# A change to a kernel

A Trainium2 kernel in raw Bass. Each change is traced through the code before it is run; then its result is given, and at the end why.

## The inputs

From the reference program:

~~~python
kernel_name = 'mk_gnn_resnorm_d2_gnn_r16_fe69d6'
_drawn_inputs = setup_inputs
def setup_inputs(seed: int=0):
    np.random.seed(seed)
    _w = jnp.asarray
    def _rec_inputs():
        import jax
        import jax.numpy as jnp
        _gk = jax.random.key(seed)
        x = -0.0004402 + 1 * jax.random.normal(jax.random.fold_in(_gk, 1), (6250, 16), jnp.float32)
        src = jax.random.randint(jax.random.fold_in(_gk, 2), (200000,), 0, 6250, jnp.int32)
        dst = jax.random.randint(jax.random.fold_in(_gk, 3), (200000,), 0, 6250, jnp.int32)
        _o = jnp.argsort(dst, stable=True)
        src = src[_o]
        dst = dst[_o]
        edge_attr_16 = -3.57403e-05 + 0.999761 * jax.random.normal(jax.random.fold_in(_gk, 12), (200000, 16), jnp.float32)
        return (x, src, dst, edge_attr_16)
    x, src, dst, edge_attr_16 = _rec_inputs()
    def _L0_gnn_setup():
        import jax, jax.numpy as jnp
        import numpy as np
        N_NODES = 1875
        N_EDGES = 18750
        IN_FEATS = 16
        OUT_FEATS = 16
        EDGE_DIM = 16
        key = jax.random.key(seed)
        ks = jax.random.split(key, 8)
        feat = jax.random.normal(ks[0], (N_NODES, IN_FEATS), dtype=jnp.float32)
        efeat = jax.random.normal(ks[1], (N_EDGES, EDGE_DIM), dtype=jnp.float32)
        W_msg = jax.random.normal(ks[2], (EDGE_DIM, IN_FEATS * OUT_FEATS), dtype=jnp.float32) * 0.1
        b_msg = jnp.zeros((IN_FEATS * OUT_FEATS,), dtype=jnp.float32)
        W_attn = jax.random.normal(ks[3], (EDGE_DIM, IN_FEATS * OUT_FEATS), dtype=jnp.float32) * 0.1
        b_attn = jnp.zeros((IN_FEATS * OUT_FEATS,), dtype=jnp.float32)
        src = jax.random.randint(ks[4], (N_EDGES,), 0, N_NODES, dtype=jnp.int32)
        dst = jax.random.randint(ks[5], (N_EDGES,), 0, N_NODES, dtype=jnp.int32)
        return {'feat': feat, 'efeat': efeat, 'W_msg': W_msg, 'b_msg': b_msg, 'W_attn': W_attn, 'b_attn': b_attn, 'src': src, 'dst': dst}
    _L0_gnn_all = _L0_gnn_setup()
    _L0_gnn_in = {k: v for k, v in _L0_gnn_all.items() if k in ('W_msg', 'b_msg', 'W_attn', 'b_attn')}
    del _L0_gnn_all
    def _L1_gnn_setup():
        import jax, jax.numpy as jnp
        import numpy as np
        N_NODES = 6250
        N_EDGES = 200000
        D_FEAT = 16
        key = jax.random.key(seed)
        k1, k2, k3 = jax.random.split(key, 3)
        x = jax.random.normal(k1, (N_NODES, D_FEAT), dtype=jnp.float32)
        edge_index = jax.random.randint(k2, (2, N_EDGES), 0, N_NODES, dtype=jnp.int64)
        edge_attr = jax.random.normal(k3, (N_EDGES, D_FEAT), dtype=jnp.float32)
        return {'x': x, 'edge_index': edge_index, 'edge_attr': edge_attr}
    _L1_gnn_all = _L1_gnn_setup()
    _L1_gnn_in = {k: v for k, v in _L1_gnn_all.items() if k in ()}
    del _L1_gnn_all
    return {'x': x, 'src': src, 'dst': dst, 'edge_attr_16': edge_attr_16, 'L0_gnn_W_msg': _L0_gnn_in['W_msg'], 'L0_gnn_b_msg': _L0_gnn_in['b_msg'], 'L0_gnn_W_attn': _L0_gnn_in['W_attn'], 'L0_gnn_b_attn': _L0_gnn_in['b_attn']}
def setup_inputs(seed=0):
    import zlib
    import numpy as np
    out = dict(_drawn_inputs(seed))
    spreads = {'L0_gnn_b_msg': (0.0, 0.1), 'L0_gnn_b_attn': (0.0, 0.1)}
    factors = {}
    for name, (base, spread) in spreads.items():
        noise = np.random.default_rng([zlib.crc32(name.encode()), seed]).standard_normal(out[name].shape)
        drawn = base * np.exp(spread * noise) if base else spread * noise
        out[name] = jnp.asarray(drawn.astype(out[name].dtype))
    for name, factor in factors.items():
        out[name] = (out[name] * factor).astype(out[name].dtype)
    return out
~~~

## The kernel

This version passes the check below. Parts that the changes do not touch are left out, as marked.

~~~python
import concourse.bass as bass
from concourse import mybir
from contextlib import ExitStack
import math
N = 6250
E = 200000
L = 8
NC = 49
NP = 128 * NC
EB = 512
NB = 391
EC = 1563
# ... lines 13 to 17 left out
ARENA = 47878
RC = 240
# ... lines 20 to 31 left out
def plan(upto):
    done, t = [-5, -1], 0
    while len(done) < NQ:
        if upto(t + 1) >= min(CH * (len(done) + 1), EC):
            done.append(t)
        else:
            t += 1
# ... lines 39 to 46 stand in the diff
NBT = NB + 5
FAKE = 32 * (NP - N)
# ... lines 49 to 55 stand in the diff
GRP, FIRST, LAST = [], [], []
for k in range(NC):
    FIRST.append(len(GRP))
    for a, n in enumerate(sizes(DEG[k])):
        GRP.append((k, sum(sizes(DEG[k])[:a]), n, a))
    LAST.append(len(GRP) - 1)
NGR = len(GRP)
PAIR, FROM = [], []
for g in range(NGR):
    FROM.append(len(PAIR))
    PAIR += [(g, 2 * x) for x in range(GRP[g][2] // 2)]
FROM.append(len(PAIR))
RING = 66
AT, OLD, at, held = [], [], 0, []
for g in range(NGR):
    n = GRP[g][2]
    if at + n > RING:
        at = 0
    over = [h for h, lo, m in held if lo < at + n and at < lo + m]
    held = [(h, lo, m) for h, lo, m in held if h not in over] + [(g, at, n)]
    AT.append(at)
    OLD.append(max(over) if over else None)
    at += n
STEPS, MADE, USED, p, c = [], {}, {}, 0, 0
while c < NGR:
    i = len(STEPS)
    cons = c if MADE.get(LAST[GRP[c][0]], i) < i else None
    spare = cons is not None and p < NGR and i % 12 == 6 and c + 1 < NGR and p > LAST[GRP[c + 1][0]]
    prod = p if not spare and p < NGR and (OLD[p] is None or USED.get(OLD[p], i) <= i - 2) else None
    STEPS.append((prod, cons))
    if prod is not None:
        MADE[p] = i
        p += 1
# ... lines 89 to 95 stand in the diff
    k, n = GRP[g][0], GRP[g][2]
    if at + n > FR:
        at = 0
    over = [h for h, lo, m in held if lo < at + n and at < lo + m] + [LAST[k - 4]] * (k >= 4)
    held = [(h, lo, m) for h, lo, m in held if h not in over] + [(g, at, n)]
    FAT.append(at)
    FOLD.append(max(over) if over else None)
    at += n
SEGS = [[g] for g in range(LAST[0] + 1)]
for g in range(LAST[0] + 1, NGR):
    if GRP[g][0] < NC - 1 and g > FIRST[GRP[g][0]] and FAT[g] > FAT[g - 1]:
# ... lines 107 to 109 left out
HMS = [x + 1 for x, seg in enumerate(SEGS) for g in seg]
FINS = {USED[LAST[k]]: k for k in range(NC)}
NST = len(STEPS) + 4
def gnn_kernel(nc, xt, dst, src, ea, es, wc, cst, cst2, out):
    f32, bf16, i32 = mybir.dt.float32, mybir.dt.bfloat16, mybir.dt.int32
    ALU, ACT, AX = mybir.AluOpType, mybir.ActivationFunctionType, mybir.AxisListType
    RECD = nc.dram_tensor("rec_d", [EP, RW], i32, kind="Internal").ap()
# ... lines 117 to 126 left out
    with ctx:
        def sb(name, shape, dt=f32):
            return ctx.enter_context(nc.sbuf_tensor(name, shape, dt))
        def sem(name):
            return ctx.enter_context(nc.semaphore(name))
        AR = sb("AR", [128, ARENA])
        def arena(lowest=0):
            used = [lowest]
            def take(shape, dt=f32):
                size = math.prod(shape[1:])
                words = size // 2 if dt == bf16 else size
                lo = used[0]
                used[0] += words + words % 2
                assert used[0] <= ARENA, used[0]
                x = AR[0:shape[0], lo:lo + words]
                x = x if dt == f32 else x.bitcast(dt)
                dims = "abcd"[:len(shape) - 1]
                if len(shape) > 2:
                    x = x.rearrange(f"p ({' '.join(dims)}) -> p {' '.join(dims)}", **dict(zip(dims, shape[1:])))
# ... lines 146 to 160 stand in the diff
        FB = prep([128, NB])
        JK = prep([128, 512])
        WF = prep([17, 512])
        WD = prep([17, 512])
        FLW = prep([1, 512], bf16)
        WH = prep([17, 3, 512], bf16)
        WSQ = prep([17, 512])
        XL = prep([125, 800])
        BK = prep([128, EB])
# ... lines 170 to 190 stand in the diff
        IDN, TRI, E127 = CS[:, 0:128], CS[:, 128:256], CS[:, 256:257]
        NVAL, RID, IO8 = CS[:, 257:307], CS[:, 307:547], CS[:, 547:555]
        SENT, ONE = CS[0:1, 555:557], CS[0:1, 557:685]
        IOTA, CAPB = CS[:, 692:820], CS[:, 820 + LOB:820 + LOB + HB]
        IDB = sb("IDB", [128, 128], bf16)
        BC = sb("BC", [128, 50])
        QF = sb("QF", [128, 50])
        QI = sb("QI", [128, 50], i32)
        EM = gen([128, 3, L * 512])
        BF = RH.rearrange("p c v k -> p (c v k)")[:, 0:4096].rearrange("p (b e) -> p b e", b=8)
        CB = sb("CB", [128, 50])
        SS = sb("SS", [128, 50])
        DG = sb("DG", [128, NC])
        T1 = gen([128, NC])
        TI = gen([128, NC], i32)
        TJ = gen([128, NC], i32)
# ... lines 207 to 210 left out
        TOT = sb("TOT", [1, 1], i32)
        SI = gen([128, NC], i32)
        GI = gen([128, NC], i32)
# ... lines 214 to 216 left out
        GJ = gen([128, NC], i32)
        GK = gen([128, NC], i32)
# ... lines 219 to 285 left out
        xoff = [0, 17 * DEG[0], 17 * (DEG[0] + DEG[1])]
        XE = reg([128, 17 * (DEG[0] + DEG[1] + DEG[2])], i32)
# ... lines 288 to 299 left out
        DEGR = reg([128, NC])
        POS = reg([128, NC])
        NODE = reg([128, NC], i32)
# ... lines 303 to 311 left out
        CNTB = sb("CNTB", [128, HB])
        LASTP = sb("LASTP", [128, HB + 1])
        VIO = sb("VIO", [128, 1])
        PW = ctx.enter_context(nc.psum_tensor("PW", [128, 4, 512], f32))
        PTB = ctx.enter_context(nc.psum_tensor("PTB", [128, L * 128], bf16))
        PX = ctx.enter_context(nc.psum_tensor("PX", [128, 3, 512], f32))
        PMB = PX[:, 0, :]
# ... lines 319 to 328 left out
        S = {n: sem(n) for n in names}
# ... lines 330 to 338 left out
        d_xe = [sem(f"d_xe{i}") for i in range(3)]
        d_ea = [sem(f"d_ea{i}") for i in range(2)]
        d_h0 = [sem(f"d_h0_{a}") for a in range(LAST[0] + 1)]
        d_hl = [sem(f"d_hl{a}") for a in range(LAST[NC - 1] - FIRST[NC - 1] + 1)]
# ... lines 343 to 355 left out
        def hg_sem(g):
            k, j0, n, a = GRP[g]
            return d_h0[a] if k == 0 else d_hl[a] if k == NC - 1 else d_h[k % 4]
        def hg_count(g):
            k, j0, n, a = GRP[g]
            if k in (0, NC - 1):
                return 16 * min(n, CAPS[k] - j0)
            return 16 * sum(CAPS[x] for x in range(1, k + 1) if x % 4 == k % 4)
        def em(g, lo=0, hi=None):
            hi = GRP[g][2] if hi is None else hi
            return EMR[:, 512 * (AT[g] + lo):512 * (AT[g] + hi)]
        def feat(g, lo=0, hi=None):
            k, j0, n, a = GRP[g]
            hi = n if hi is None else hi
            return HGF[:, 16 * (FAT[g] + lo):16 * (FAT[g] + hi)]
        def edge(k):
            lo = xoff[k % 3]
            return XE[:, lo:lo + 17 * DEG[k]].bitcast(f32).rearrange("p (j w) -> p j w", w=17)[:, :, 1:17]
        def part(k, lo, hi):
            return XP[:, roff[k % 2]:roff[k % 2] + DEG[k], lo:hi]
        def upper(x):
            return x.bitcast(bf16)[:, :, 1::2]
        def twice(x):
            return x.unsqueeze(2).broadcast_to([128, x.shape[1], 2, 16])
        block = ctx.enter_context(nc.Block())
        @block.sync
        def _(sp):
            sp.dma_start(FI[:, :], dst.rearrange("(b e) -> e b", e=EB)[0:1, 1:1 + NB],
                         allow_slow_non_contiguous=True).then_inc(S["d_f"], 16)
            sp.dma_start(CS[:, :], cst).then_inc(S["d_cs"], 16)
            sp.dma_start(WF[:, :], wc).then_inc(S["d_w"], 16)
            sp.dma_start(XL[:, :], xt[0:N, :].rearrange("(p c) w -> p (c w)", p=125)).then_inc(S["d_x"], 16)
            sp.dma_start(CS2[:, :], cst2).then_inc(S["d_c2"], 16)
            def features(q):
                n = min(QE, EC - QE * q)
# ... lines 391 to 396 stand in the diff
            sp.wait_ge(S["g_m"], 2)
            for k, part in enumerate((0, 0, 0, 1, 1, 2)):
                sp.dma_start(WS[16 * k:16 * k + 16, :], WH[0:16, part, :]).then_inc(S["d_w2"], 16)
# ... lines 400 to 405 left out
            def regular():
                sp.wait_ge(S["d_y"], 16 * NC)
                sp.dma_start(XNN, xt[0:NP, :].rearrange("(p c) k -> p c k", c=NC)).then_inc(S["d_xn"], 16)
# ... lines 409 to 413 left out
                sp.dma_start(out[127 * NC:N, :].unsqueeze(0), YB[127:128, 0:N - 127 * NC, :]).then_inc(S["d_out"], 16)
                sp.wait_ge(S["d_out"], 48)
            def general():
# ... lines 417 to 427 left out
                def record(q):
# ... lines 429 to 431 left out
                    sp.dma_start(RECD[o:o + 128 * n, :].rearrange("(p c) w -> p c w", p=128),
                                 RB[:, q % 2, 0:n, :].bitcast(i32))\
# ... lines 434 to 444 left out
                sp.dma_start(XN[:, :, :], xt[0:NP, :].rearrange("(p c) k -> p c k", c=NC)).then_inc(S["d_xn"], 16)
# ... lines 446 to 448 left out
                def mask(t):
# ... lines 450 to 452 left out
                    sp.dma_start(MK[:, t % 3, :], MKD[t:t + 1, :].broadcast_to([128, MW])).then_inc(d_mk[t % 3], 16)
# ... lines 454 to 464 left out
                def masks(t, nt, pace):
# ... lines 466 to 478 left out
                    if t == 6:
                        sp.wait_ge(S["d_fl"], 64)
                        for h in range(2):
                            for k in range(2):
                                sp.dma_start(FLG2[:, k, h, :], FLD[k:k + 1, :].broadcast_to([128, RC])).then_inc(S["d_fg"], 16)
                    if t == 8:
                        sp.dma_start(tiles[:, NS:RC, :], DI[:, :].unsqueeze(1).broadcast_to([128, RC - NS, DW])).then_inc(S["d_ini"], 16)
# ... lines 486 to 503 left out
                sp.dma_start(out[127 * NC:N, :].unsqueeze(0), Y2[127:128, 0:N - 127 * NC, :]).then_inc(S["d_out"], 16)
# ... lines 505 to 507 left out
        def _(g):
            g.memset(FLW[:, :], 0.0).then_inc(S["g_m"], 1)
            g.wait_ge(S["g_m"], 1)
            flv = FLW[:, :].rearrange("p (i a o) -> p i a o", a=2, o=16)
            g.memset(flv[:, :, 0, :], PADS).then_inc(S["g_m"], 1)
            g.memset(ONES[:, :], 1.0).then_inc(S["g_m"], 1)
            g.memset(LASTP[:, 0:1], 0.0).then_inc(S["g_m"], 1)
            g.wait_ge(S["g_m"], 4)
            g.memset(LT[96:99, :, :], 1.0).then_inc(S["g_m"], 1)
            g.wait_ge(S["g_m"], 5)
            g.memset(HGF[:, :], 0.0).then_inc(S["g_m"], 1)
            g.memset(NRM[:, :], 0.0).then_inc(S["g_m"], 1)
            g.memset(RAW[:, :], 0.0).then_inc(S["g_m"], 1)
            dv = dst.rearrange("(b e) -> b e", e=EB)
            g.wait_ge(S["v_q0"], 1)
            g.indirect_dma_start(BK[:, :], None, dv, bass.IndirectOffsetOnAxis(ap=QI[:, 0:1], axis=0)).then_inc(S["d_b0"], 16)
# ... lines 524 to 532 stand in the diff
                        g.wait_ge(S["v_sa"], k - 2)
                        g.wait_ge(S["a_p"], 4 * (k - 3) + 3)
                        for h in range(FIRST[k - 3], LAST[k - 3] + 1):
                            g.wait_ge(hg_sem(h), hg_count(h))
                    lo = xoff[k % 3]
# ... lines 538 to 564 stand in the diff
                for k in range(NC - 5, NC):
                    results(k)
            def general():
                for c in range(50):
# ... lines 569 to 571 left out
                    g.indirect_dma_start(BF[:, c % 8, :], None, dv,
                                         bass.IndirectOffsetOnAxis(ap=QI[:, c:c + 1], axis=0)).then_inc(d_bl[c % 8], 16)
# ... lines 574 to 584 left out
                def feats(c0, c1):
                    for c in range(c0, c1):
# ... lines 587 to 589 left out
                        g.indirect_dma_start(RB[:, q % 2, c % CH, 48:64], None, xt,
                                             bass.IndirectOffsetOnAxis(ap=SR[:, c:c + 1], axis=0)).then_inc(d_hg[q % 2], 16)
# ... lines 592 to 594 left out
                for c in range(NC):
                    g.indirect_dma_start(RTD, bass.IndirectOffsetOnAxis(ap=SI[:, c:c + 1], axis=0), NV[:, c, :], None,
# ... lines 597 to 603 left out
                g.dma_start(NIDD[0:1].unsqueeze(0), SENT[:, 0:1]).then_inc(S["d_s1"], 16)
                g.dma_start(NIDD[NR + 1:NR + 2].unsqueeze(0), SENT[:, 1:2]).then_inc(S["d_s1"], 16)
# ... lines 606 to 618 left out
                def rows(t, cover):
# ... lines 620 to 626 left out
                    g.indirect_dma_start(REC[:, t % 4, :].bitcast(i32), None, RECD,
                                         bass.IndirectOffsetOnAxis(ap=E0[:, t:t + 1], axis=0)).then_inc(d_rec[t % 4], 16)
# ... lines 629 to 639 left out
                for c in range(NC):
# ... lines 641 to 644 left out
                    g.indirect_dma_start(DTT[:, q % 2, c % GC, :], None, DTD,
                                         bass.IndirectOffsetOnAxis(ap=GI[:, c:c + 1], axis=0)).then_inc(d_dt[q % 2], 16)
            fork(g, regular, general)
        @block.scalar
        def _(a):
# ... lines 650 to 653 left out
            a.activation(WSQ[:, :], WF[:, :], ACT.Square).then_inc(S["a_sq"], 1)
            a.wait_ge(S["d_x"], 16)
            a.activation(XL[:, :], XL[:, :], ACT.Square).then_inc(S["a_sq"], 1)
            def squares(q):
                n = min(QE, EC - QE * q)
# ... lines 659 to 665 stand in the diff
                    c = BY_ACT[x]
                    if x >= 2:
                        a.wait_ge(S["a_c"], x - 1)
                    at = WLO + 32 * c - HALF[c]
                    a.activation(JKA[:, x % 2, 0:2 * HALF[c]], WRUN[:, at:at + 2 * HALF[c]], ACT.Sign, bias=NB05[:, c:c + 1],
                                 accum_out=RAW[:, c:c + 1]).then_inc(S["a_c"], 1)
            squares(0)
# ... lines 673 to 681 stand in the diff
                def evac(g):
                    n = GRP[g][2]
                    a.wait_ge(S["p_T"], g + 1)
# ... lines 685 to 687 left out
                def sums(k):
                    a.wait_ge(S["p_g"], LAST[k] + 1)
# ... lines 690 to 695 left out
                def weights(g):
                    k, j0, n, x = GRP[g]
# ... lines 698 to 700 left out
                def first(k):
                    d = DEG[k]
                    a.wait_ge(S["v_ev"], k + 1)
                    if k >= 2:
                        a.wait_ge(S["p_T"], LAST[k - 2] + 1)
                    a.activation(part(k, 99, 100)[:, 1:d, :], VLD[:, 1:d].unsqueeze(2), ACT.Relu, bias=1.0, scale=-1.0).then_inc(S["a_p"], 1)
# ... lines 707 to 710 left out
                def second(k):
                    a.wait_ge(S["v_x1"], k + 1)
                    if k >= 2:
                        a.wait_ge(S["p_T"], LAST[k - 2] + 1)
                    a.activation(part(k, 0, 96).rearrange("p j (x w) -> p j x w", x=2)[:, :, :, 16:32], twice(upper(RM[:, 0:DEG[k], :])),
                                 ACT.Copy).then_inc(S["a_p"], 1)
                a.wait_ge(S["g_m"], 6)
# ... lines 718 to 721 left out
                for i in range(NST + 1):
# ... lines 723 to 730 left out
                    if c is not None:
                        x, w, shift = weights(c)
                        a.wait_ge(S["v_M"], GRP[c][0] + 1)
# ... lines 734 to 749 left out
            def general():
# ... lines 751 to 805 left out
                a.activation(FXS[:, :, :], PW[0:120, :, :].rearrange("p (h b) w -> p h (b w)", h=2)[:, :, 0:DW], ACT.Copy)\
# ... lines 807 to 823 left out
        def _(pe):
            pe.wait_ge(S["d_cs"], 16)
            pe.wait_ge(S["v_p"], 1)
            pe.matmul(PMB[:, 0:NB], ONE, FF[:, :], start=True, stop=True).then_inc(S["p_f"], 1)
            pe.wait_ge(S["g_m"], 7)
            pe.wait_ge(S["a_sq"], 1)
            pe.matmul(PDR, ONES[0:17, :], WSQ[:, :], start=True, stop=True).then_inc(S["p_c"], 1)
            pe.wait_ge(S["v_id"], 1)
            for q in range(NQE):
# ... lines 833 to 844 stand in the diff
                    for z in range(4):
                        i = pe.matmul(PX[0:1, 2, 128 * z:128 * z + 128], NRM[:, 4 + z:5 + z], IDN, start=True, stop=True)
                    i.then_inc(S["p_v"], 1)
# ... lines 848 to 854 stand in the diff
                pe.wait_ge(S["d_w2"], 160)
                pe.wait_ge(S["v_id"], 1)
                def T(g):
                    k, j0, n, a = GRP[g]
# ... lines 859 to 862 left out
                    for j in range(n):
                        i = pe.transpose(PTB[0:K, 128 * j:128 * j + 128], part(k, 0, K)[:, j0 + j, :], IDB[:, :])
                    i.then_inc(S["p_T"], 1)
                def W(g, x):
# ... lines 867 to 871 left out
                    for j in range(2):
                        lo = 128 * (PAIR[s][1] + j)
                        i = pe.matmul(PAIRS[s % 2][:, j, :], LT[:, g % 3, lo:lo + 128], WS[:, :], start=True, stop=True)
                    i.then_inc(S["p_W"], 1)
                def gsum(g, lo, hi):
                    k, j0, n, a = GRP[g]
                    for j in range(lo, min(hi, n)):
# ... lines 879 to 886 left out
                        i = pe.matmul(PDR, IDN, x, start=(a == 0 and j == 0),
                                      stop=(g == LAST[k] and j == n - 1))
# ... lines 889 to 894 left out
                for i in range(NST):
# ... lines 896 to 898 left out
                    ahead = [(p, x) for x in range(2, GRP[p][2] // 2)] if p is not None else []
# ... lines 900 to 907 left out
            def general():
                pe.wait_ge(S["v_srch"], 1)
                pe.wait_ge(S["v_p"], 3)
                pe.matmul(PMB[:, 0:1], TRI, INC[:, NC - 1:NC], start=True, stop=True).then_inc(S["p_o"], 1)
                pe.wait_ge(S["v_p"], 4)
                pe.transpose(PMB[0:4, 0:128], F4[:, :, RC - 1], IDN).then_inc(S["p_x"], 1)
                pe.wait_ge(S["v_p"], 5)
                pe.transpose(PMB[:, 0:4], CX[:, 0:128], CS[0:4, 0:4]).then_inc(S["p_y"], 1)
# ... lines 916 to 957 left out
                def products(t, nt, pace):
# ... lines 959 to 965 left out
                    if t < nt:
                        pe.wait_ge(S["v_rmax"], t + 1)
                        pe.transpose(PMB[:, 0:128], MX[:, 0:128], IDN)
                        pe.transpose(PMB[:, 128:256], MX[:, 128:256], IDN).then_inc(S["p_mT"], 1)
# ... lines 970 to 974 left out
                    if t < nt:
                        pe.wait_ge(S["v_scan"], 2 * t + 2)
                        pe.transpose(PMB[:, 256:384], MT[:, t % 2, 0:128], IDN)
                        pe.transpose(PMB[:, 384:512], MT[:, t % 2, 128:256], IDN).then_inc(S["p_MB"], 1)
# ... lines 979 to 991 left out
                for h in range(2):
                    for c in range(5):
                        for k in range(2):
                            to = PMB[:, RC * (1 - k) + 120 * h:RC * (1 - k) + 120 * h + 120] if c == 4 else \
                                PW[:, c // 2 + 2 * (1 - k), RC * (c % 2) + 120 * h:RC * (c % 2) + 120 * h + 120]
# ... lines 997 to 999 left out
                for h in range(2):
                    for c in range(5):
                        of = (SCR[12], SCR[13], SCR[14])[c // 2]
                        at = (RC * (c % 2) if c < 4 else 0) + 120 * h
                        i = pe.transpose(PW[0:120, 2 * h + c // 4, 128 * (c % 4):128 * (c % 4) + 128], of[:, at:at + 120], IDN)
# ... lines 1005 to 1007 left out
        def _(v):
            chain = [0]
            lk = ctx.enter_context(nc.semaphore("v_link"))
            def link(i):
                chain[0] += 1
                i.then_inc(lk, 1)
                v.wait_ge(lk, chain[0])
# ... lines 1015 to 1017 left out
            v.tensor_copy(IDB[:, :], IDN).then_inc(S["v_id"], 1)
            v.wait_ge(S["p_f"], 1)
            link(v.tensor_scalar(JK[:, 0:NB], PMB[:, 0:NB], NVAL[:, 0:1], None, ALU.is_lt, ALU.add, accum_out=BC[:, 0:1]))
            v.tensor_copy(QI[:, 0:1], BC[:, 0:1]).then_inc(S["v_q0"], 1)
            v.tensor_copy(FB[:, :], PMB[:, 0:NB])
            v.wait_ge(S["a_w"], 1)
            v.tensor_tensor(WD[:, :], WF[:, :], WH[:, 0, :], ALU.subtract).then_inc(S["v_w"], 1)
            v.wait_ge(S["d_b0"], 16)
# ... lines 1026 to 1031 stand in the diff
            v.wait_ge(S["p_c"], 1)
            v.tensor_reduce(WID[:, 2:3], PX[0:1, 2, :], AX.X, ALU.max)
            v.wait_ge(S["a_sq"], 2)
            link(v.tensor_reduce(NRM[0:125, 5:6], XL[:, :], AX.X, ALU.max))
            v.wait_ge(S["d_c2"], 16)
            v.wait_ge(S["d_wr"], 16)
            for x, c in enumerate(BY_DVE):
                if x >= 2:
                    v.wait_ge(S["v_c"], x - 1)
                at = WLO + 32 * c - HALF[c]
                v.tensor_scalar((JK, JK2)[x % 2][:, 0:2 * HALF[c]], WRUN[:, at:at + 2 * HALF[c]], NVAL[:, c:c + 1], None,
                                ALU.is_lt, ALU.add, accum_out=RAW[:, c:c + 1]).then_inc(S["v_c"], 1)
            v.wait_ge(S["v_c"], len(BY_DVE))
            v.wait_ge(S["a_c"], len(BY_ACT))
            link(v.tensor_tensor(RAT[:, :], RAW[:, :], SCL, ALU.mult))
# ... lines 1047 to 1058 stand in the diff
            link(v.tensor_tensor(RAT[:, :], RAT[:, :], WWC, ALU.is_ge))
# ... lines 1060 to 1067 stand in the diff
            link(v.tensor_copy(JK[:, 0:HB], total))
            link(v.tensor_tensor_scan(SUF[:, :][:, ::-1], JK[:, 0:HB][:, ::-1], JK[:, 0:HB][:, ::-1], 0.0, ALU.add, ALU.max))
# ... lines 1070 to 1076 stand in the diff
            link(v.tensor_scalar(KI[:, :], KI[:, :], 7, None, ALU.logical_shift_right))
            link(v.tensor_copy(KF[:, :], KI[:, :]))
            link(v.scalar_tensor_tensor(QFR[:, :], KF[:, :], -128.0, RK[:, :], ALU.mult, ALU.add))
            def onehot(c0, c1):
                m = c1 - c0
# ... lines 1082 to 1089 stand in the diff
            onehot(*CUTS[0])
            onehot(*CUTS[1])
            for q in range(NQE):
                v.wait_ge(S["p_sq"], q + 1)
                i = v.tensor_reduce(NRM[:, q:q + 1], PW[:, q, 0:min(QE, EC - QE * q)], AX.X, ALU.max)
            link(i)
            v.tensor_reduce(NRM[:, 4:5], NRM[:, 0:NQE], AX.X, ALU.max).then_inc(S["v_nrm"], 1)
            onehot(*CUTS[2])
            link(v.tensor_tensor(JK[:, 128:128 + HB], SUF[:, :], CAPB, ALU.is_gt))
            link(v.tensor_reduce(VIO[:, :], JK[:, 128:128 + HB], AX.X, ALU.add))
# ... lines 1100 to 1106 left out
            common = chain[0]
            def regular():
                v.wait_ge(S["p_perm"], 1)
                v.tensor_copy(E0I, PDN[:, NC:2 * NC]).then_inc(S["v_tab"], 1)
# ... lines 1111 to 1117 stand in the diff
                    d = DEG[k]
                    if k >= 2:
                        v.wait_ge(S["v_hm"], HMS[LAST[k - 2]])
                    if k >= 1:
                        v.wait_ge(S["a_p"], 4 * (k - 1) + 1)
                    link(v.tensor_scalar(VLD[:, 0:d], IOTA[:, 0:d], DEGR[:, k:k + 1], None, ALU.is_lt))
                    link(v.tensor_scalar(FLR2[:, k % 2, 0:d], VLD[:, 0:d], LOW, 1.0, ALU.mult, ALU.add))
                    v.wait_ge(d_xe[k % 3], 16 * (k // 3 + 1))
                    v.tensor_tensor(edge(k), edge(k), VLD[:, 0:d].unsqueeze(2).broadcast_to([128, d, 16]), ALU.mult)\
                     .then_inc(S["v_ev"], 1)
                def diff(k):
# ... lines 1129 to 1131 left out
                    v.tensor_tensor(RM[:, 0:DEG[k], :], edge(k), upper(edge(k)), ALU.subtract).then_inc(S["v_x1"], 1)
                def low(k):
                    v.wait_ge(S["v_x1"], k + 1)
                    if k >= 2:
                        v.wait_ge(S["p_T"], LAST[k - 2] + 1)
                    x = RM[:, 0:DEG[k], :]
                    v.tensor_tensor(part(k, 32, 48), x, upper(x), ALU.subtract).then_inc(S["v_x3"], 1)
                def floors(lo, hi):
                    k, j0 = GRP[lo][0:2]
                    for g in range(lo, hi):
                        v.wait_ge(hg_sem(g), hg_count(g))
                    if lo == FIRST[k]:
                        v.wait_ge(S["v_ev"], k + 1)
                    n = sum(GRP[g][2] for g in range(lo, hi))
                    h = feat(lo, 0, n).rearrange("p (j i) -> p j i", i=16)
                    v.tensor_tensor(h, h, FLR2[:, k % 2, j0:j0 + n].unsqueeze(2).broadcast_to([128, n, 16]), ALU.max)\
                     .then_inc(S["v_hm"], 1)
                def mult(s):
                    g, j = PAIR[s]
                    k = GRP[g][0]
# ... lines 1152 to 1157 left out
                    hb = feat(g, j, j + 2).unsqueeze(2).broadcast_to([128, 32, 32])
# ... lines 1159 to 1161 left out
                def collapse(k):
                    n = FROM[LAST[k] + 1] - FROM[FIRST[k]]
                    v.wait_ge(S["v_mult"], FROM[LAST[k] + 1])
# ... lines 1165 to 1201 left out
                for i in range(NST):
                    p, c = STEPS[i] if i < len(STEPS) else (None, None)
                    nx = STEPS[i + 1][0] if i + 1 < len(STEPS) else None
                    ahead = [FROM[p] + x for x in range(GRP[p][2] // 2)] if p is not None else []
# ... lines 1206 to 1211 left out
                    if p is not None and p == LAST[GRP[p][0]]:
                        collapse(GRP[p][0])
                    if c is not None:
                        gm(c, 1)
                    if nx is not None:
                        k = GRP[nx][0]
                        if k in (0, NC - 1):
                            floors(nx, nx + 1)
                        elif nx == FIRST[k]:
                            for seg in SEGS:
                                if GRP[seg[0]][0] == k:
# ... lines 1223 to 1235 left out
                link(v.tensor_scalar(RCG, DG[:, :], 1.0, None, ALU.max))
# ... lines 1237 to 1240 left out
                link(layernorm(0))
                link(v.tensor_tensor(YA, YB, YN[:, :, 16:32], ALU.add))
                layernorm(1).then_inc(S["v_ln"], 1)
# ... lines 1244 to 1249 stand in the diff
                                             accum_out=BC[:, c:c + 1]))
                    s = slice(5 * g5, 5 * g5 + 5)
                    v.tensor_copy(QI[:, s], BC[:, s]).then_inc(S["v_q"], 1)
                for c in range(50):
                    v.wait_ge(d_bl[c % 8], 16 * (c // 8 + 1))
                    v.tensor_scalar(JK[:, :], BF[:, c % 8, :], NVAL[:, c:c + 1], None, ALU.is_lt, ALU.add,
                                    accum_out=CB[:, c:c + 1]).then_inc(S["v_blk"], 1)
                    v.wait_ge(S["v_blk"], c + 1)
                link(v.scalar_tensor_tensor(SS[:, :], BC[:, :], float(EB), CB[:, :], ALU.mult, ALU.add))
                link(v.tensor_scalar(SS[:, :], SS[:, :], float(-EB), None, ALU.add))
                link(v.tensor_tensor(DG[:, :], SS[:, 1:50], SS[:, 0:49], ALU.subtract))
                v.tensor_tensor(DG[:, :], DG[:, :], PADM, ALU.mult).then_inc(S["v_srch"], 1)
# ... lines 1262 to 1275 left out
                link(v.tensor_scalar(T1[:, :], DG[:, :], 7.0, None, ALU.add))
# ... lines 1277 to 1285 left out
                link(v.tensor_copy(OFF[:, :], PMB[:, 0:1]))
                link(v.tensor_scalar(NV[:, :, 3], T1[:, :], OFF[:, 0:1], None, ALU.add))
                link(v.tensor_copy(NV[:, :, 0], NVAL[:, 0:NC]))
                link(v.tensor_copy(NV[:, :, 1], SS[:, 0:49]))
                link(v.tensor_copy(NV[:, :, 2], SS[:, 1:50]))
                link(v.tensor_scalar(T1[:, :], NRW[:, :], 0.0, NONE, ALU.is_equal, ALU.mult))
# ... lines 1292 to 1324 left out
                v.tensor_scalar(RCN[:, :], R1[:, :], float(L), 0.0, ALU.min, ALU.max).then_inc(S["v_rr"], 1)
# ... lines 1326 to 1328 left out
                v.scalar_tensor_tensor(RN[:, :], R3[:, :], float(N), F5[:, 0, :], ALU.mult, ALU.max).then_inc(S["v_rr"], 1)
# ... lines 1330 to 1343 left out
                v.tensor_tensor(FLT[:, :, 0:1], TN[:, :, 1:2], TN[:, :, 0:1], ALU.is_equal).then_inc(S["v_tr"], 1)
                v.tensor_tensor(FLT[:, :, 1:2], TN[:, :, 128:129], TN[:, :, 1:2], ALU.is_equal).then_inc(S["v_tr"], 1)
# ... lines 1346 to 1362 left out
                def feat(t):
                    if t >= 2:
                        v.wait_ge(S["a_m"], 2 * t - 2)
                    v.wait_ge(d_rec[t % 4], 16 * (t // 4 + 1))
                    h = REC[:, t % 4, :].rearrange("p (j w) -> p j w", w=RW)[:, :, 48:64]
                    v.tensor_tensor(HM[:, t % 2, :].rearrange("p (j k) -> p j k", k=16), h,
                                    FLO[:, t, :].unsqueeze(2).broadcast_to([128, L, 16]), ALU.max).then_inc(S["v_hm"], 1)
                def edges(t):
# ... lines 1371 to 1373 left out
                    v.tensor_tensor(EV[:, t % 3, :].rearrange("p (j k) -> p j k", k=16), ef,
                                    VAL[:, t, :].unsqueeze(2).broadcast_to([128, L, 16]), ALU.mult).then_inc(S["v_ev"], 1)
# ... lines 1376 to 1474 left out
                v.tensor_tensor(SCR[14][:, 0:RC], PMB[:, RC:QW], SCR[3][:, 0:RC], ALU.add).then_inc(S["v_fx"], 1)
# ... lines 1476 to 1495 left out
                def bc(a):
                    return a.unsqueeze(2).broadcast_to([128, NC, 16])
# ... lines 1498 to 1509 left out
                link(v.tensor_scalar(T1[:, :], DG[:, :], 1.0, None, ALU.max))
# ... lines 1511 to 1515 left out
def kernel(**inputs):
    import numpy as np
    import concourse.bacc as bacc
    from concourse.bass_utils import run_bass_kernel_spmd as run
    x, ea = np.asarray(inputs["x"]), np.asarray(inputs["edge_attr_16"])
    src, dst = np.asarray(inputs["src"]), np.asarray(inputs["dst"])
    xt = np.concatenate([x, np.ones((N, 16), x.dtype)])
    eap = np.concatenate([ea, np.zeros((EP - E, 16), ea.dtype)])
    srcp = np.concatenate([src, np.zeros(EP - E, src.dtype)])
    es = np.concatenate([np.concatenate([src.astype(np.int32)[:, None], ea.astype(np.float32).view(np.int32)], 1),
                         np.zeros((FAKE + BINS, 17), np.int32)])
    dstp = np.concatenate([np.full(EB, -1, dst.dtype), dst, (N + np.arange(FAKE) // 32).astype(dst.dtype),
                           np.full((NBT - 1) * EB - E - FAKE, 1 << 20, dst.dtype)])
    wa, wm = (np.asarray(inputs[f"L0_gnn_W_{k}"]).reshape(16, 16, 1, 16) for k in ("attn", "msg"))
    ba, bm = (np.asarray(inputs[f"L0_gnn_b_{k}"]).reshape(1, 16, 1, 16) for k in ("attn", "msg"))
    wc = np.concatenate([np.concatenate([wa, wm], 2), np.concatenate([ba, bm], 2)], 0).reshape(17, 512)
    cst = np.zeros((128, 884), np.float32)
    p = np.arange(128)
    cst[:, 0:128] = np.eye(128)
    cst[:, 128:256] = p[:, None] < p[None, :]
    cst[127, 256] = 1
    cst[:, 257:307] = p[:, None] * NC + np.arange(50)
    cst[:, 307:547] = p[:, None] * RC + np.arange(RC)
    cst[:, 547:555] = np.arange(8)
# ... lines 1540 to 1555 stand in the diff
    for name, a in (("xt", xt), ("dst", dstp), ("src", srcp), ("ea", eap), ("es", es), ("wc", wc), ("cst", cst), ("cst2", cst2)):
        a = np.ascontiguousarray(a)
        arrays[f"in_{name}"] = a
        args.append(nc.dram_tensor(f"in_{name}", a.shape, mybir.dt.from_np(a.dtype), kind="ExternalInput").ap())
    o = nc.dram_tensor("out_0", (N, 16), mybir.dt.float32, kind="ExternalOutput").ap()
# ... lines 1561 to 1563 left out
~~~

## The check

Each version is built for the chip and then run in the instruction-level simulator with its race detector on. The run must end, and the outputs must be finite and agree with the reference within bounds. A version can fail by a data race, a semaphore race, a deadlock, NaN or inf, wrong values, a read of memory that it has not written, or a refusal by the build. The simulator fills memory that was never written with NaN and refuses most reads of bytes that still belong to an earlier tile.

## Change 1, to the kernel above

~~~diff
--- before.py
+++ after.py
@@ -39,8 +39,11 @@
     cover = [max(q for q in range(NQ) if done[q] + 5 <= t) for t in range(RC)]
     return upto, {t: q for q, t in enumerate(done)}, cover
 FULL = plan(lambda t: min(EC, 64 + 8 * t))
-CAPS = [56, 45, 43, 41, 40, 40, 39, 38, 38, 37, 37, 36, 36, 36, 35, 35, 35, 34, 34, 34, 33, 33, 33, 32, 32, 32, 32, 31,
-        31, 31, 30, 30, 30, 29, 29, 29, 28, 28, 28, 27, 27, 27, 26, 26, 25, 24, 24, 23, 21]
+RCAPS = [56, 45, 43, 41, 40, 40, 39, 38, 38, 37, 37, 36, 36, 36, 35, 35, 34, 34, 34, 33, 33, 33, 33, 32, 32, 32, 31, 31, 31,
+         31, 30, 30, 30, 29, 29, 29, 28, 28, 28, 27, 27, 26, 26, 25, 25, 24, 23, 22]
+RANKS = [1, 2, 3, 4, 5, 0] + list(range(6, NC - 1))
+CAPS = [56] + [RCAPS[x] for x in RANKS]
+RK1 = NC - 1
 DEG = [c + c % 2 for c in CAPS]
 BINS = 64
 LOB, HB = 21, 26
@@ -49,7 +52,7 @@
 HALF = [0] + [12 + math.ceil(5.5 * math.sqrt(32 * c)) for c in range(1, NC + 1)]
 WLO = max(h - 32 * c for c, h in enumerate(HALF))
 RUNW = WLO + 32 * NC + HALF[NC]
-BY_ACT = [4, 9, 14, 19, 24] + [2, 7, 29, 34, 39, 44, 48]
+BY_ACT = [c for c in range(1, NC + 1) if c % 5 in (2, 4)]
 BY_DVE = [c for c in range(1, NC + 1) if c not in BY_ACT]
 def sizes(d):
     return min((s for s in ([8] * e + [6] * f for e in range(9) for f in range(4)) if sum(s) == d), key=len)
@@ -89,7 +92,8 @@
     if cons is not None:
         USED[c] = i
         c += 1
-CUTS = [(0, 17), (17, 33), (33, NC)]
+CUTS = [(0, 16), (16, 32), (32, RK1)]
+SOON = 6
 FR = 112
 FAT, FOLD, at, held = [], [], 0, []
 for g in range(NGR):
@@ -146,15 +150,15 @@
                 return x
             return take
         gen, reg = arena(), arena()
-        prep = arena(ARENA - 26600)
-        OH = prep([128, HB, NC])
-        CUM = prep([128, HB, NC])
-        KI = prep([128, NC], i32)
-        KF = prep([128, NC])
-        QFR = prep([128, NC])
-        OHK = prep([128, NC, NC])
-        RH = prep([128, NC, 2, NC])
-        OHQ = prep([128, NC, 128])
+        prep = arena(ARENA - 26360)
+        OH = prep([128, HB, RK1])
+        CUM = prep([128, HB, RK1])
+        KI = prep([128, RK1], i32)
+        KF = prep([128, RK1])
+        QFR = prep([128, RK1])
+        OHK = prep([128, RK1, NC])
+        RH = prep([128, RK1, 2, NC])
+        OHQ = prep([128, RK1, 128])
         ONES = prep([128, 128])
         FI = prep([1, NB], i32)
         FF = prep([1, NB])
@@ -170,21 +174,22 @@
         WRUN = prep([128, RUNW])
         JK2 = prep([128, 512])
         JKA = prep([128, 2, 512])
-        CS2 = prep([128, 302])
+        CS2 = prep([128, 352])
         NB05, SCL, OFS, KKC = (CS2[:, 50 * x:50 * x + 50] for x in range(4))
-        WWC, PADM = CS2[:, 200:250], CS2[:, 250:299]
+        WWC, PADM, RPOS = CS2[:, 200:250], CS2[:, 250:299], CS2[:, 300:300 + NC]
         RAW = prep([128, 50])
         RAT = prep([128, 50])
         E5 = prep([128, 1])
         RI = prep([128, 1], i32)
-        DGC = prep([128, NC])
-        PK = prep([128, NC])
-        RK = prep([128, NC])
+        R0 = prep([128, 1], i32)
+        DGC = prep([128, RK1])
+        PK = prep([128, RK1])
+        RK = prep([128, RK1])
         WV = prep([1, 4])
         QE = EC // NQE + 1
-        chk = arena(2400)
+        chk = arena(16 * FR + 17 * DEG[0])
         EAL = chk([128, 2, 16 * QE])
-        SQ = chk([128, 2, QE, 16], bf16)
+        SQ = chk([128, 2, 16, QE + 1], bf16)
         NRM = sb("NRM", [128, 8])
         WID = sb("WID", [1, 4])
         CS = sb("CS", [128, 884])
@@ -391,6 +396,7 @@
                 sp.dma_start(EAL[:, q % 2, 0:16 * n], ea.rearrange("(p c) w -> p (c w)", p=128)[:, 16 * QE * q:16 * QE * q + 16 * n])\
                   .then_inc(d_ea[q % 2], 16)
             features(0)
+            sp.wait_ge(d_xe[0], 16)
             features(1)
             sp.wait_ge(S["a_w"], 2)
             sp.wait_ge(S["v_w"], 2)
@@ -524,9 +530,20 @@
             g.wait_ge(S["v_e0"], 1)
             g.indirect_dma_start(WRUN[:, :], None, dst.unsqueeze(1), bass.IndirectOffsetOnAxis(ap=RI[:, 0:1], axis=0))\
              .then_inc(S["d_wr"], 16)
+            g.wait_ge(S["v_e0"], 2)
+            g.indirect_dma_start(XE[:, 0:17 * DEG[0]], None, es, bass.IndirectOffsetOnAxis(ap=R0[:, 0:1], axis=0)).then_inc(d_xe[0], 16)
+            g.wait_ge(S["g_m"], 6)
+            def gather(k, h):
+                j0, n = GRP[h][1:3]
+                for j in range(j0, min(j0 + n, CAPS[k])):
+                    at = xoff[k % 3] + 17 * j
+                    g.indirect_dma_start(feat(h, j - j0, j - j0 + 1), None, xt,
+                                         bass.IndirectOffsetOnAxis(ap=XE[:, at:at + 1], axis=0)).then_inc(hg_sem(h), 16)
+            g.wait_ge(d_xe[0], 16)
+            for h in range(SOON):
+                gather(0, h)
             def regular():
                 g.wait_ge(S["v_tab"], 1)
-                g.wait_ge(S["g_m"], 6)
                 def runs_of(k):
                     if k >= 3:
                         g.wait_ge(S["v_x1"], k - 2)
@@ -538,27 +555,24 @@
                     g.indirect_dma_start(XE[:, lo:lo + 17 * DEG[k]], None, es,
                                          bass.IndirectOffsetOnAxis(ap=E0I[:, k:k + 1], axis=0)).then_inc(d_xe[k % 3], 16)
                 def feats(k):
-                    lo = xoff[k % 3]
                     g.wait_ge(d_xe[k % 3], 16 * (k // 3 + 1))
                     for h in range(FIRST[k], LAST[k] + 1):
                         if FOLD[h] is not None:
                             g.wait_ge(S["v_mult"], FROM[FOLD[h] + 1])
                         if h == FIRST[k] + 1 and k + 1 < NC:
                             runs_of(k + 1)
-                        j0, n = GRP[h][1:3]
-                        for j in range(j0, min(j0 + n, CAPS[k])):
-                            g.indirect_dma_start(feat(h, j - j0, j - j0 + 1), None, xt,
-                                                 bass.IndirectOffsetOnAxis(ap=XE[:, lo + 17 * j:lo + 17 * j + 1], axis=0))\
-                             .then_inc(hg_sem(h), 16)
+                        gather(k, h)
                 def results(k):
                     g.wait_ge(S["a_out"], k + 1)
                     g.wait_ge(S["v_sa"], k + 1)
                     g.indirect_dma_start(YD, bass.IndirectOffsetOnAxis(ap=NODE[:, k:k + 1], axis=0), OUTR[:, k, :], None)\
                      .then_inc(S["d_y"], 16)
-                runs_of(0)
+                runs_of(1)
                 g.memset(XP[:, :, 96:99], 1.0).then_inc(S["g_m"], 1)
                 g.memset(XP[:, 0:roff[1] + 1:roff[1], 99], 0.0).then_inc(S["g_m"], 1)
-                for k in range(NC):
+                for h in range(SOON, LAST[0] + 1):
+                    gather(0, h)
+                for k in range(1, NC):
                     feats(k)
                     if k >= 5:
                         results(k - 5)
@@ -659,7 +673,7 @@
                 a.wait_ge(d_ea[q % 2], 16 * (q // 2 + 1))
                 if q >= 2:
                     a.wait_ge(S["p_sq"], q - 1)
-                a.activation(SQ[:, q % 2, 0:n, :], EAL[:, q % 2, 0:16 * n].rearrange("p (e w) -> p e w", w=16), ACT.Square)\
+                a.activation(SQ[:, q % 2, :, 0:n], EAL[:, q % 2, 0:16 * n].rearrange("p (e w) -> p w e", w=16), ACT.Square)\
                  .then_inc(S["a_sq"], 1)
             def counts(lo, hi):
                 for x in range(lo, hi):
@@ -673,9 +687,8 @@
             a.wait_ge(S["d_c2"], 16)
             a.wait_ge(S["d_wr"], 16)
             a.wait_ge(S["g_m"], 8)
-            counts(0, 5)
+            counts(0, len(BY_ACT))
             squares(1)
-            counts(5, len(BY_ACT))
             squares(2)
             squares(3)
             def regular():
@@ -833,12 +846,12 @@
                 n = min(QE, EC - QE * q)
                 pe.wait_ge(S["a_sq"], q + 3)
                 for w in range(16):
-                    if q == 2 and w == 10:
-                        pe.wait_ge(S["v_hist"], 1)
-                        pe.matmul(PMB[:, 0:HB], TRI, CNTB[:, :], start=True, stop=True)
-                        pe.matmul(PMB[:, HB:2 * HB], ONES[:, :], CNTB[:, :], start=True, stop=True).then_inc(S["p_hist"], 1)
-                    i = pe.matmul(PW[:, q, 0:n], IDB[:, :], SQ[:, q % 2, 0:n, w], start=(w == 0), stop=(w == 15))
+                    i = pe.matmul(PW[:, q, 0:n], IDB[:, :], SQ[:, q % 2, w, 0:n], start=(w == 0), stop=(w == 15))
                 i.then_inc(S["p_sq"], 1)
+                if q == 0:
+                    pe.wait_ge(S["v_hist"], 1)
+                    pe.matmul(PMB[:, 0:HB], TRI, CNTB[:, :], start=True, stop=True)
+                    pe.matmul(PMB[:, HB:2 * HB], ONES[:, :], CNTB[:, :], start=True, stop=True).then_inc(S["p_hist"], 1)
             for x, (c0, c1) in enumerate(CUTS):
                 if x == 2:
                     pe.wait_ge(S["v_nrm"], 1)
@@ -848,7 +861,7 @@
                 pe.wait_ge(S["v_perm"], x + 1)
                 for c in range(c0, c1):
                     i = pe.matmul(PDN[:, 0:2 * NC], OHQ[:, c, :], RH[:, c, :, :].rearrange("p v k -> p (v k)"),
-                                  start=(c == 0), stop=(c == NC - 1))
+                                  start=(c == 0), stop=(c == RK1 - 1))
             i.then_inc(S["p_perm"], 1)
             def regular():
                 pe.wait_ge(S["g_m"], 10)
@@ -1026,6 +1039,7 @@
             link(v.tensor_scalar(JK[:, :], BK[:, :], NVAL[:, 0:1], None, ALU.is_lt, ALU.add, accum_out=CB[:, 0:1]))
             link(v.scalar_tensor_tensor(E5[:, :], BC[:, 0:1], float(EB), CB[:, 0:1], ALU.mult, ALU.add))
             v.tensor_scalar(RI[:, :], E5[:, :], float(-WLO), None, ALU.add).then_inc(S["v_e0"], 1)
+            v.tensor_scalar(R0[:, :], E5[:, :], float(-EB), None, ALU.add).then_inc(S["v_e0"], 1)
             v.wait_ge(S["a_w"], 2)
             v.tensor_tensor(WH[:, 2, :], WD[:, :], WH[:, 1, :], ALU.subtract).then_inc(S["v_w"], 1)
             v.wait_ge(S["g_m"], 8)
@@ -1047,12 +1061,12 @@
             link(v.scalar_tensor_tensor(SS[:, :], RAT[:, :], E5[:, 0:1], OFS, ALU.add, ALU.add))
             link(v.tensor_tensor(DG[:, :], SS[:, 1:50], SS[:, 0:49], ALU.subtract))
             link(v.tensor_tensor(DG[:, :], DG[:, :], PADM, ALU.mult))
-            link(v.tensor_scalar(DGC[:, :], DG[:, :], float(LOB), float(LOB + HB - 1), ALU.max, ALU.min))
-            link(v.tensor_tensor(OH, DGC[:, :].unsqueeze(1).broadcast_to([128, HB, NC]),
-                                 IOTA[:, LOB:LOB + HB].unsqueeze(2).broadcast_to([128, HB, NC]), ALU.is_equal))
+            link(v.tensor_scalar(DGC[:, :], DG[:, 1:NC], float(LOB), float(LOB + HB - 1), ALU.max, ALU.min))
+            link(v.tensor_tensor(OH, DGC[:, :].unsqueeze(1).broadcast_to([128, HB, RK1]),
+                                 IOTA[:, LOB:LOB + HB].unsqueeze(2).broadcast_to([128, HB, RK1]), ALU.is_equal))
             ohf, cumf = (x.rearrange("p b c -> p (b c)") for x in (OH, CUM))
             link(v.tensor_tensor_scan(cumf, ohf, ohf, 0.0, ALU.add, ALU.max))
-            link(v.tensor_copy(LASTP[:, 1:HB + 1], CUM[:, :, NC - 1]))
+            link(v.tensor_copy(LASTP[:, 1:HB + 1], CUM[:, :, RK1 - 1]))
             v.tensor_tensor(CNTB[:, :], LASTP[:, 1:HB + 1], LASTP[:, 0:HB], ALU.subtract).then_inc(S["v_hist"], 1)
             link(v.scalar_tensor_tensor(RAT[:, :], RAT[:, :], 2.0, KKC, ALU.mult, ALU.add))
             link(v.tensor_tensor(RAT[:, :], RAT[:, :], RAT[:, :], ALU.mult))
@@ -1060,8 +1074,8 @@
             link(v.tensor_reduce(NRM[:, 6:7], RAT[:, :], AX.X, ALU.max))
             link(v.tensor_scalar(JK[:, 0:NC], DG[:, :], float(CAPS[0]), None, ALU.is_gt))
             link(v.tensor_reduce(NRM[:, 7:8], JK[:, 0:NC], AX.X, ALU.max))
-            link(v.tensor_scalar(PK[:, :], DG[:, :], 63.0, None, ALU.min))
-            link(v.scalar_tensor_tensor(PK[:, :], NVAL[:, 0:NC], 64.0, PK[:, :], ALU.mult, ALU.add))
+            link(v.tensor_scalar(PK[:, :], DG[:, 1:NC], 63.0, None, ALU.min))
+            link(v.scalar_tensor_tensor(PK[:, :], NVAL[:, 1:NC], 64.0, PK[:, :], ALU.mult, ALU.add))
             v.wait_ge(S["p_hist"], 1)
             total = PMB[:, HB:2 * HB]
             base = JK[:, 256:256 + HB]
@@ -1070,7 +1084,7 @@
             link(v.tensor_tensor(base, SUF[:, :], total, ALU.subtract))
             link(v.scalar_tensor_tensor(base, base, -1.0, LASTP[:, 0:HB], ALU.add, ALU.subtract))
             link(v.tensor_tensor(base, base, PMB[:, 0:HB], ALU.add))
-            link(v.tensor_tensor(CUM, CUM, base.unsqueeze(2).broadcast_to([128, HB, NC]), ALU.add))
+            link(v.tensor_tensor(CUM, CUM, base.unsqueeze(2).broadcast_to([128, HB, RK1]), ALU.add))
             link(v.tensor_tensor(CUM, CUM, OH, ALU.mult))
             link(v.tensor_reduce(RK[:, :], CUM.rearrange("p b c -> p c b"), AX.X, ALU.add))
             link(v.tensor_copy(KI[:, :], RK[:, :]))
@@ -1082,8 +1096,8 @@
                 v.tensor_tensor(OHQ[:, c0:c1, :], QFR[:, c0:c1].unsqueeze(2).broadcast_to([128, m, 128]),
                                 IOTA.unsqueeze(1).broadcast_to([128, m, 128]), ALU.is_equal)
                 link(v.tensor_tensor(OHK[:, c0:c1, :], KF[:, c0:c1].unsqueeze(2).broadcast_to([128, m, NC]),
-                                     IOTA[:, 0:NC].unsqueeze(1).broadcast_to([128, m, NC]), ALU.is_equal))
-                for x, val in enumerate((PK, SS)):
+                                     RPOS.unsqueeze(1).broadcast_to([128, m, NC]), ALU.is_equal))
+                for x, val in enumerate((PK, SS[:, 1:NC])):
                     i = v.tensor_tensor(RH[:, c0:c1, x, :], OHK[:, c0:c1, :],
                                         val[:, c0:c1].unsqueeze(2).broadcast_to([128, m, NC]), ALU.mult)
                 i.then_inc(S["v_perm"], 1)
@@ -1111,7 +1125,9 @@
                 link(v.tensor_copy(PKI, PDN[:, 0:NC]))
                 link(v.tensor_scalar(DGI, PKI, 63, None, ALU.bitwise_and))
                 link(v.tensor_copy(DEGR, DGI))
+                link(v.tensor_copy(DEGR[:, 0:1], DG[:, 0:1]))
                 link(v.tensor_scalar(NODE, PKI, 6, None, ALU.logical_shift_right))
+                link(v.tensor_copy(NODE[:, 0:1], NVAL[:, 0:1]))
                 v.wait_ge(S["v_tab"], 1)
                 v.tensor_scalar(POS, DEGR, 0.0, None, ALU.is_gt)
                 def valid(k):
@@ -1244,6 +1260,9 @@
             def general():
                 chain[0] = common
                 v.wait_ge(S["p_perm"], 1)
+                v.wait_ge(d_xe[0], 16)
+                for h in range(SOON):
+                    v.wait_ge(hg_sem(h), hg_count(h))
                 for g5 in range(10):
                     for c in range(5 * g5, 5 * g5 + 5):
                         link(v.tensor_scalar(JK[:, 0:NB], FB[:, :], NVAL[:, c:c + 1], None, ALU.is_lt, ALU.add,
@@ -1540,16 +1559,17 @@
     cst[0, 555:557] = -1, -2
     cst[0, 557:685] = 1
     cst[:, 692:820] = p[None, :]
-    cst[:, 820:884] = [128 * sum(c >= d for c in CAPS) for d in range(BINS)]
+    cst[:, 820:884] = [128 * sum(c >= d for c in RCAPS) for d in range(BINS)]
     c = np.arange(50)
     half = np.array(HALF, np.float32)
     act = np.isin(c, BY_ACT)
-    cst2 = np.zeros((128, 302), np.float32)
+    cst2 = np.zeros((128, 352), np.float32)
     cst2[:, 0:50] = 0.5 - (p[:, None] * NC + c)
     cst2[:, 50:100] = np.where(act, -0.5, 1.0)
     cst2[:, 100:150] = 32 * c - half + np.where(act, half, 0.0) - EB
     cst2[:, 150:200] = np.where(act | (c == 0), 0.0, -2 * half)
     cst2[:, 200:250] = np.where(c == 0, 1.0, 4 * half * half)
+    cst2[:, 300:300 + NC] = [-1] + RANKS
     cst2[:, 250:299] = p[:, None] * NC + np.arange(NC) < N
     nc = bacc.Bacc("TRN2", target_bir_lowering=False, num_devices=1)
     arrays, args = {}, []
~~~

### Trace

1. Hunks in order.
- `RCAPS`, `RANKS`, `CAPS`, `RK1 = NC - 1`: column 0 becomes fixed, the other 48 are ranked.
- `BY_ACT`: which count columns ScalarE takes.
- `CUTS` ends at `RK1`; `SOON = 6` added.
- `prep` starts at `ARENA - 26360`; `OH`, `CUM`, `KI`, `KF`, `QFR`, `OHK`, `RH`, `OHQ` lose a column.
- `CS2` 352 wide with `RPOS`; `R0` added; `DGC`, `PK`, `RK` narrower; `chk` starts at `16 * FR + 17 * DEG[0]`; `SQ` becomes `[128, 2, 16, QE + 1]`.
- Sync: `sp.wait_ge(d_xe[0], 16)` before `features(1)`.
- GpSimd: slot 0 of `XE` and the first six groups are gathered before the fork; `runs_of(0)` goes away.
- ScalarE: square layout transposed; all counts precede `squares(1)`.
- TensorE: histogram matmuls move after q = 0; `SQ` index and `RK1` stop.
- VectorE: `R0`, column slices 1:NC, `RPOS`, column 0 of `DEGR` and `NODE`, waits in `general`.
- Host: `RCAPS` in `CAPB`, `cst2` widened.

2. Capacity tables. `RCAPS` has 29 + 19 = 48 entries and `RANKS` is 5 + 1 + 42 = 48, so `CAPS` has 49. `CAPS[6]` is `RCAPS[0]` = 56. Does k = 6 fit its slots? `xoff` slot 6 % 3 = 0 is 17*DEG[0] = 952 words and DEG[6] = 56, so it fits exactly; `part` uses `roff[0]`, the even slot that k = 0 also uses. k = 1 and k = 2 (46, 44) are the largest others in their `XE` slots. `RPOS = [-1] + RANKS` puts rank 0 at column 6 and leaves column 0 unmatched, which the two `tensor_copy` lines into `DEGR[:, 0:1]` and `NODE[:, 0:1]` fill. Consistent.

3. `BY_ACT`: c in 1..49 with c % 5 in (2, 4) gives 20 columns. `counts(0, len(BY_ACT))` covers them and the VectorE wait uses `len(BY_ACT)`, so the counts agree. `HALF` does not change, so `RUNW` does not either.

4. Prep space at the top. Savings: `OH` and `CUM` 26 words each (1274 to 1248), `KI`/`KF`/`QFR` 2 each by padding, `OHK` 50, `RH` 98, `OHQ` 128: 334. `DGC`/`PK`/`RK` save 6 more. Additions: `CS2` 50, `R0` 2. Net 288 less, while the region shrinks by 240. The end stays within `ARENA` by 48 words more than before.

5. Does `chk` still end below `prep`? `NQE` is not printed, but `squares(0)` to `squares(3)`, the four banks of `PW` and `NRM[:, 4:5]` as the maximum of `NRM[:, 0:NQE]` fix it at 4. `QE` = 1563 // 4 + 1 = 391.
- Start: 16*112 + 17*56 = 1792 + 952 = 2744.
- `EAL`: 2*16*391 = 12512 words, ending at 15256.
- `SQ`: 2*16*392 = 12544 bf16, 6272 words, ending at 21528.
- `prep` start: 47878 - 26360 = 21518.
`SQ` occupies words 15256 to 21527 and `OH`, the first `prep` tensor, starts at 21518. They overlap by ten words. Before the change the end was 2400 + 12512 + 6256 = 21168 against 21278, a gap of 110. `take` only asserts `used[0] <= ARENA`, so the build accepts the overlap.

6. Are the ten shared words live? Word 21518 is 6262 words, or bf16 element 12524, into `SQ`. Minus the 6272 elements of buffer 0 that is 6252 in buffer 1; minus 15*392 = 5880 it is w = 15, e = 372. The shared elements are `SQ[:, 1, 15, 372:392]`. For q = 1, n = 391, so `SQ[:, q % 2, :, 0:n]` writes e = 372 to 390 there. For q = 3, n = 1563 - 1173 = 390, which writes 372 to 389. The padding column alone does not cover the overlap. On the other side the words are `OH[:, 0, 0:10]`, which the `ALU.is_equal` instruction writes and the scan and `CUM * OH` read.

7. Does anything order the two? VectorE waits `v.wait_ge(S["a_c"], len(BY_ACT))` before it reaches `OH`. On ScalarE those increments belong to `counts`, which comes before `squares(1)`. `squares(1)` itself waits only on `d_ea[1]`, which `features(1)` on sync raises after `d_xe[0]`; the `q >= 2` wait on `p_sq` does not apply. So VectorE's `OH` write waits on nothing from `squares(1)`, and `squares(1)` waits on nothing from `OH`. ScalarE and VectorE are independent engines, and the Trainium skill's architecture overview says that unsynchronised access to the same memory by two of them is a real hazard. The write by `squares(1)` and the writes and reads of `OH` are unordered on every schedule.

8. Later trips. TensorE waits `v_hist` after q = 0, before reading buffer 1 for q = 1, so that read follows the `OH` write and sees changed words. `squares(3)` waits `p_sq` >= 2, which is after `v_hist`, but nothing orders it after `v.tensor_tensor(CUM, CUM, OH, ALU.mult)`. If squares land in `OH` before that product, ranks go wrong; values are a second consequence.

9. Deadlock question over the moved histogram. PE after q = 0 waits `v_hist`; VectorE needs `p_c` (earlier on PE), `a_sq` 2, `a_c` 20 and `d_wr`. ScalarE's counts need `d_c2`, `d_wr`, `g_m` 8. None needs a later PE step. Sync's `d_xe[0]` wait needs the gather at `v_e0` = 2, which needs `d_b0` and not `features(1)`. No cycle.

10. Early gathers. `R0` is E5 - 512, the edge offset without padding; `v_e0` reaches 2 after it. `g.wait_ge(S["g_m"], 6)` covers the `HGF` memset. Six groups of at most 8 are gathered, the rest by `range(SOON, LAST[0] + 1)`; `hg_count` for k = 0 is 16*min(n, CAPS[0] - j0), met per group. `general` waits for all of them before it reuses the arena. `chk` at 2744 is chosen to clear `HGF` and slot 0; the line that places `HGF` in `reg` is left out. This closes as far as printed.

11. Forecast. The scheduling edits hold together, but the moved bases and the `QE + 1` pitch make the tail of `SQ` buffer 1 share ten words with the head of `OH`, and ScalarE and VectorE touch them with no order between them. The race detector should report that pair before any output is compared; wrong ranks would come after it.

Verdict before the run: it fails with a data race (chance of passing: 4 in 100).

### Result

The version failed with a data race.

~~~text
RaceCondition: Single-core race (core 0)
WRITE(AR) without proper synchronization with prior op WRITE(AR) which is Activation instruction #26, but this WRITE is only synchronized with Activation instructions through #25.
Prior Instruction I-15509 : ACT Activation wait:S[d_ea1]>=16 out=[dt.bfloat16@AR_set+36784:[[95756, 128], [392, 16], [1, 391]]] in=[dt.float32@AR_set+9000:[[47878, 128], [1, 16], [16, 391]], 0, 1, 0] func=ActivationFunctionType.Square  update:S[a_sq]++1
Current Instruction I-48578 : DVE TensorTensor wait:S[v_link]>=9 out=[dt.float32@AR_set+21518:[[47878, 128], [1, 1248]]] in=[dt.float32@AR_set+46850:[[47878, 128], [0, 26], [1, 48]], dt.float32@CS_set+713:[[884, 128], [1, 26], [0, 48]]] op=AluOpType.is_equal  update:S[v_link]++1
~~~

## Trying a fix

Step 5 found this overlap. The message's ACT output starts at word 36784/2 = 18392, buffer 1 of `SQ`, and ends in word 21527; the DVE output is `OH` at 21518. Moving `prep` up ten words separates them and keeps the `QE + 1` pitch and early gathers.

~~~diff
--- before.py
+++ after.py
@@ -151,5 +151,5 @@
             return take
         gen, reg = arena(), arena()
-        prep = arena(ARENA - 26360)
+        prep = arena(ARENA - 26350)
         OH = prep([128, HB, RK1])
         CUM = prep([128, HB, RK1])
~~~

`prep` now starts at 21528, exactly where `SQ` ends, and stays even. Its printed tensors total 25480 words, so it ends at 47008, under `ARENA` and under the 47046 of the passing version; nothing above that old end is newly touched. The wait chains stay as they are. The remaining risk is a fault the race hid, such as the early gathers meeting a left-out tile, or wrong ranks from `RPOS`; steps 9 and 10 speak against most of it. Chance of passing: 87 in 100.

The patched version passed the check.

The run confirms that the race is gone and that the early gathers, the ranked columns and the reordered squares pass together; no run tested any of those hunks alone, and the patched version was not run on a chip. The patch cures the fault: it adds no wait and gives up ten words of room at the top. `SQ` now ends exactly at `prep`'s start, so an assert there would guard that boundary.

## Why change 1 failed

The deciding rule is the message's: two engines' writes to the same bytes need an order. The Trainium skill's architecture overview calls unsynchronised access a real hazard, so a chip could lose squares or corrupt the one-hot table; that damage was not run. Before the change `counts(5, len(BY_ACT))` followed `squares(1)` on ScalarE, so VectorE's wait on `a_c` also put the write by `squares(1)` before `OH`; the change moved all the counts ahead of it and so took that order away. No wait ordered `squares(3)` and `OH` even then: only the 110 words between the end of `SQ` and the start of `prep` kept them apart.

The trace in hindsight. The forecast before the first run was right. Steps 5 to 7 decided it: the two region bounds, the shared elements and the missing wait.

Step 8 is false in "sees changed words": TensorE's q = 1 read sees them only if `OH` is written after `squares(1)`. In the other order it reads the squares, and `OH` is the damaged side if they land before VectorE's last read of it.

The overlap with `squares(3)` in step 8 is absent from the patched version. Step 5 inferred `NQE` = 4 from printed uses; the message's stride of 392 and its offset 9000, which is 2744 + 16*391, support the resulting `QE`. Steps 9 and 10 rested partly on left-out lines; the simulator's pass of the patched version shows no deadlock or clash there on the path that it ran.

To carry over. When a change resizes or moves buffers carved from one arena by separate base offsets, add up where each lower region ends against the next region's start, because here the only assert guards the end of the whole arena. For any shared words, check that a wait orders the engines that use them, and check it again when an instruction moves past the increments which that wait counts.
